# Start-up of the fused gated cross-attention and FFN kernel: split first loads, tensor-engine warm-up, early activation-table touch and a reordered prologue

A Trainium2 kernel in Tile, reviewed for correctness before it was run.

## The reference

~~~python
import numpy as np
import jax
import jax.numpy as jnp
def _softmax(x, axis=-1):
    return jax.nn.softmax(x, axis=axis)
def _gelu(x):
    return jax.nn.gelu(x, approximate=True)
def _silu(x):
    return jax.nn.silu(x)
def _sigmoid(x):
    return jax.nn.sigmoid(x)
def _layernorm(x, axis=-1, eps=1e-05):
    m = jnp.mean(x, axis=axis, keepdims=True)
    v = jnp.var(x, axis=axis, keepdims=True)
    return (x - m) / jnp.sqrt(v + eps)
def _scatter_add(tgt, idx, src, axis=0):
    return tgt.at[idx].add(src)
def _segment_sum(src, seg, n):
    return jax.ops.segment_sum(src, seg, n)
kernel_name = 'mk_flamingo_gated_d1_seqx_r8_e848cc'
def setup_inputs(seed: int=0):
    np.random.seed(seed)
    _w = jnp.asarray
    def _rec_inputs():
        import jax
        import jax.numpy as jnp
        _rk = jax.random.key(seed)
        x = 4.136e-05 + 0.9999 * jax.random.normal(jax.random.fold_in(_rk, 1), (32, 128, 128), jnp.float32)
        _lenS = 128 - jax.random.randint(jax.random.fold_in(_rk, 7), (32,), 0, max(1, 128 // 4) + 1, jnp.int32)
        _lenS2 = 128 - jax.random.randint(jax.random.fold_in(_rk, 8), (32,), 0, max(1, 128 // 4) + 1, jnp.int32)
        _ctx_2048P = jax.random.normal(jax.random.fold_in(_rk, 11), (32, 16, 256), jnp.float32)
        _ctx_2048c = jax.random.dirichlet(jax.random.fold_in(_rk, 511), 0.3 * jnp.ones((16,), jnp.float32), (32, 128))
        _ctx_2048t = jnp.einsum('bsk,bkd->bsd', _ctx_2048c, _ctx_2048P)
        _ctx_2048t = _ctx_2048t * jax.lax.rsqrt(jnp.mean(jnp.square(_ctx_2048t)) + 1e-12) * 0.953939
        ctx_2048 = -0.000392918 + 0.999932 * (_ctx_2048t + 0.3 * jax.random.normal(jax.random.fold_in(_rk, 611), (32, 128, 256), jnp.float32))
        itok_Bx1_68_817 = jax.random.randint(jax.random.fold_in(_rk, 12), (32, 1), 68, 818, jnp.int32)
        _g = jax.random.normal(jax.random.fold_in(_rk, 9001), (2, 1), jnp.float32)
        _g = jnp.sign(_g) * jnp.maximum(jnp.abs(_g), 1.0) + (_g == 0) * 1.0
        g_xattn = _g[0]
        g_ffn = _g[1]
        return (x, ctx_2048, itok_Bx1_68_817, g_xattn, g_ffn)
    x, ctx_2048, itok_Bx1_68_817, g_xattn, g_ffn = _rec_inputs()
    def _L0_xattn_setup():
        import jax, jax.numpy as jnp
        import numpy as np
        UNITS = 128
        NUM_HEADS = 16
        MASK_VALUE = -1000000000000.0
        def _split_heads(x, n):
            B, S, D = x.shape
            return x.reshape(B, S, n, D // n).transpose(0, 2, 1, 3)
        key = jax.random.key(seed)
        k1, k2, k3, k4 = jax.random.split(key, 4)
        B, S = (8, 128)
        memory = jax.random.normal(k1, (B, S, 2 * UNITS), dtype=jnp.float32)
        query = jax.random.normal(k2, (B, S, UNITS), dtype=jnp.float32)
        b = jax.random.normal(k3, (S,), dtype=jnp.float32)
        seq_len = jax.random.randint(k4, (B, 1), 0, S, dtype=jnp.int32)
        return {'memory': memory, 'query': query, 'b': b, 'seq_len': seq_len}
    _L0_xattn_all = _L0_xattn_setup()
    _L0_xattn_in = {k: v for k, v in _L0_xattn_all.items() if k in ('b',)}
    del _L0_xattn_all
    def _L0_ffn_setup():
        import jax, jax.numpy as jnp
        import numpy as np
        B, S, D_MODEL, D_FF, E, R, TOP_K = (4, 256, 128, 512, 8, 16, 2)
        key = jax.random.key(seed)
        ks = jax.random.split(key, 9)
        sd = 1.0 / np.sqrt(D_MODEL)
        return {'hidden_states': jax.random.normal(ks[0], (B, S, D_MODEL), jnp.float32), 'wi': jax.random.normal(ks[1], (D_FF, D_MODEL), jnp.float32) * sd, 'bi': jax.random.normal(ks[2], (D_FF,), jnp.float32) * 0.01, 'wo': jax.random.normal(ks[3], (D_MODEL, D_FF), jnp.float32) * (1.0 / np.sqrt(D_FF)), 'bo': jax.random.normal(ks[4], (D_MODEL,), jnp.float32) * 0.01, 'lora_A': jax.random.normal(ks[5], (E, R, D_MODEL), jnp.float32) * sd, 'lora_B': jax.random.normal(ks[6], (E, D_FF, R), jnp.float32) * 0.02, 'gate_w': jax.random.normal(ks[7], (E, D_MODEL), jnp.float32) * sd, 'gate_b': jax.random.normal(ks[8], (E,), jnp.float32) * 0.01}
    _L0_ffn_all = _L0_ffn_setup()
    _L0_ffn_in = {k: v for k, v in _L0_ffn_all.items() if k in ('wi', 'bi', 'wo', 'bo', 'lora_A', 'lora_B', 'gate_w', 'gate_b')}
    del _L0_ffn_all
    return {'x': x, 'ctx_2048': ctx_2048, 'itok_Bx1_68_817': itok_Bx1_68_817, 'g_xattn': g_xattn, 'g_ffn': g_ffn, 'L0_xattn_b': _L0_xattn_in['b'], 'L0_ffn_wi': _L0_ffn_in['wi'], 'L0_ffn_bi': _L0_ffn_in['bi'], 'L0_ffn_wo': _L0_ffn_in['wo'], 'L0_ffn_bo': _L0_ffn_in['bo'], 'L0_ffn_lora_A': _L0_ffn_in['lora_A'], 'L0_ffn_lora_B': _L0_ffn_in['lora_B'], 'L0_ffn_gate_w': _L0_ffn_in['gate_w'], 'L0_ffn_gate_b': _L0_ffn_in['gate_b']}
def reference(x, ctx_2048, itok_Bx1_68_817, g_xattn, g_ffn, L0_xattn_b, L0_ffn_wi, L0_ffn_bi, L0_ffn_wo, L0_ffn_bo, L0_ffn_lora_A, L0_ffn_lora_B, L0_ffn_gate_w, L0_ffn_gate_b):
    import jax
    import jax.numpy as jnp
    def _L0_xattn_ref(memory, query, b, seq_len):
        import jax, jax.numpy as jnp
        import numpy as np
        UNITS = 128
        NUM_HEADS = 16
        MASK_VALUE = -1000000000000.0
        def _split_heads(x, n):
            B, S, D = x.shape
            return x.reshape(B, S, n, D // n).transpose(0, 2, 1, 3)
        B, S, _ = query.shape
        dh = UNITS // NUM_HEADS
        k_mem, v_mem = jnp.split(memory, 2, axis=2)
        Q = _split_heads(query, NUM_HEADS) * dh ** (-0.5)
        Kh = _split_heads(k_mem, NUM_HEADS)
        Vh = _split_heads(v_mem, NUM_HEADS)
        logits = jnp.einsum('bhqd,bhkd->bhqk', Q, Kh) + b
        valid = (jnp.arange(S)[None, :] < seq_len[:, 0:1]).astype(jnp.float32)
        logits = logits + MASK_VALUE * (1.0 - valid)[:, None, None, :]
        weights = jax.nn.softmax(logits, axis=-1)
        out = jnp.einsum('bhqk,bhkd->bhqd', weights, Vh)
        return out.transpose(0, 2, 1, 3).reshape(B, S, UNITS)
    def _L0_ffn_ref(hidden_states, wi, bi, wo, bo, lora_A, lora_B, gate_w, gate_b):
        import jax, jax.numpy as jnp
        import numpy as np
        B, S, D_MODEL, D_FF, E, R, TOP_K = (4, 256, 128, 512, 8, 16, 2)
        logits = jnp.einsum('bsd,ed->bse', hidden_states, gate_w) + gate_b
        scores = jax.nn.softmax(logits, axis=-1)
        top_v, top_i = jax.lax.top_k(scores, TOP_K)
        val_sum = top_v.sum(axis=-1)
        out = jnp.zeros_like(hidden_states)
        for e in range(E):
            count = (top_i == e).sum(axis=-1).astype(hidden_states.dtype)
            gate = count * val_sum
            inter = jnp.einsum('bsd,fd->bsf', hidden_states, wi) + bi + jnp.einsum('bsr,fr->bsf', jnp.einsum('bsd,rd->bsr', hidden_states, lora_A[e]), lora_B[e])
            h = jax.nn.relu(inter)
            expert_out = jnp.einsum('bsf,df->bsd', h, wo) + bo
            out = out + gate[..., None] * expert_out
        return out
    x = x + jnp.tanh(g_xattn[0]) * _L0_xattn_ref(ctx_2048, _layernorm(x, axis=-1), L0_xattn_b, itok_Bx1_68_817)
    x = x + jnp.tanh(g_ffn[0]) * _L0_ffn_ref(_layernorm(x, axis=-1), L0_ffn_wi, L0_ffn_bi, L0_ffn_wo, L0_ffn_bo, L0_ffn_lora_A, L0_ffn_lora_B, L0_ffn_gate_w, L0_ffn_gate_b)
    return x
_drawn_inputs = setup_inputs
def setup_inputs(seed=0):
    import zlib
    import numpy as np
    out = dict(_drawn_inputs(seed))
    spreads = {}
    factors = {'L0_ffn_bi': 8.0, 'L0_ffn_bo': 6.976, 'L0_ffn_gate_b': 8.0}
    for name, (base, spread) in spreads.items():
        noise = np.random.default_rng([zlib.crc32(name.encode()), seed]).standard_normal(out[name].shape)
        drawn = base * np.exp(spread * noise) if base else spread * noise
        out[name] = jnp.asarray(drawn.astype(out[name].dtype))
    for name, factor in factors.items():
        out[name] = (out[name] * factor).astype(out[name].dtype)
    return out
~~~

## The kernel before

This version passed the check below.

~~~python
from contextlib import ExitStack
import concourse.bass as bass
import concourse.tile as tile
from concourse import mybir
from concourse._compat import with_exitstack
from concourse.masks import make_identity
FP = mybir.dt.float32
I32 = mybir.dt.int32
AF = mybir.ActivationFunctionType
ALU = mybir.AluOpType
AX = mybir.AxisListType
P = 128
B, S, D = 32, 128, 128
H, DH = 16, 8
HS = 16
NS = 4
HB = 2
HH = NS * HB
GB = 4
NGRP = B // GB
E, R, DFF = 8, 16, 512
NFC = DFF // P
EPS = 1e-5
MASK_VALUE = -1.0e12
FP_MIN = 2.0**-126
PLAN = [
    [
        ("logits", 0), ("moments0",), ("relu", 2, 0), ("attend0", 0), ("bias", 2, 2), ("again",),
        ("second", 2, 0), ("turn",), ("bias", 2, 3), ("second", 2, 1), ("max", 0), ("common", 2, 2),
        ("sum", 2, 0), ("own", 2, 2), ("exp", 1),
    ],
    [
        ("logits", 1), ("attended",), ("queries", 0), ("common", 2, 3), ("turned",), ("sum", 2, 1),
        ("normalise",), ("relu", 2, 2), ("queries", 1), ("max", 1), ("result",), ("residual",),
        ("exp", 0), ("second", 2, 2), ("moments1",), ("keys",), ("group_values", -1),
        ("attend1", 1),
    ],
    [
        ("logits", 0), ("max", 0), ("own", 2, 3), ("exp", 1), ("attend0", 0), ("relu", 2, 3),
        ("again",), ("attended",), ("scale", 1), ("turn",), ("queries", 0), ("second", 2, 3),
        ("token", 1, 1), ("token", 1, 0), ("moments0",), ("sum", 2, 3), ("sum", 2, 2), ("turned",),
    ],
    [
        ("logits", 1), ("result",), ("queries", 1), ("out", 2, 0), ("token", 1, 2), ("token", 1, 3),
        ("max", 1), ("bias", 2, 1), ("result_out", 2, 0), ("tokens", 1), ("exp", 0), ("residual",),
        ("moments1",), ("attend1", 1), ("keys",), ("normalise",),
    ],
    [
        ("logits", 0), ("attend0", 0), ("tokens_sb", 1), ("max", 0), ("exp", 1), ("again",),
        ("turn",), ("moments0",), ("attended",), ("project", 1, 1), ("gates", 1, 1),
        ("project", 1, 0), ("gates", 1, 0), ("turned",), ("project_sb", 1, 1), ("normalise",),
        ("out", 2, 1), ("scores", 1), ("result_out", 2, 1), ("exps", 1), ("keys",), ("queries", 0),
        ("softmax", 1),
    ],
    [
        ("logits", 1), ("attend1", 1), ("max", 1), ("queries", 1), ("choice", 1, 0), ("result",),
        ("out", 2, 2), ("residual",), ("exp", 0), ("project_sb", 1, 0), ("moments1",),
        ("common", 1, 1), ("result_out", 2, 2),
    ],
    [
        ("logits", 0), ("max", 0), ("again",), ("exp", 1), ("masked", 1, 0), ("turn",),
        ("moments0",), ("turned",), ("choice", 1, 1), ("attend0", 0), ("features", 1, 0),
        ("features_sb", 1, 0), ("common", 1, 0), ("masked", 1, 1), ("keys",), ("attended",),
        ("queries", 0), ("own", 1, 0), ("group_keys", -2), ("result",),
    ],
    [
        ("logits", 1), ("normalise",), ("attend1", 1), ("features", 1, 1), ("residual",),
        ("moments1",), ("exp", 0), ("weight", 1), ("features_sb", 1, 1), ("own", 1, 1),
        ("relu", 1, 1), ("max", 1), ("bias", 1, 0), ("out", 2, 3), ("queries", 1),
        ("result_out", 2, 3),
    ],
]
END = [
    ("attend0", 0), ("bias", 2, 3), ("relu", 2, 0), ("attended",), ("result",), ("residual",),
    ("second", 2, 1), ("moments1",), ("second", 2, 0), ("common", 2, 2), ("scale", 1),
    ("own", 2, 2), ("token", 1, 1), ("sum", 2, 0), ("token", 1, 0), ("token", 1, 3), ("relu", 2, 2),
    ("common", 2, 3), ("token", 1, 2), ("own", 2, 3), ("sum", 2, 1), ("second", 2, 2),
    ("tokens", 1), ("relu", 2, 3), ("tokens_sb", 1), ("sum", 2, 2), ("second", 2, 3),
    ("project", 1, 1), ("sum", 2, 3), ("gates", 1, 1), ("project", 1, 0), ("bias", 2, 1),
    ("gates", 1, 0), ("common", 1, 1), ("out", 2, 0), ("project_sb", 1, 0), ("bias", 2, 2),
    ("scores", 1), ("exps", 1), ("softmax", 1), ("common", 1, 0), ("out", 2, 1),
    ("project_sb", 1, 1), ("choice", 1, 0), ("masked", 1, 0), ("choice", 1, 1),
    ("result_out", 2, 0), ("masked", 1, 1), ("common", 1, 3), ("weight", 1), ("bias", 1, 3),
    ("features", 1, 0), ("common", 1, 2), ("features_sb", 1, 0), ("own", 1, 0),
    ("result_out", 2, 1), ("features", 1, 1), ("bias", 1, 0), ("out", 2, 2), ("result_out", 2, 2),
    ("own", 1, 2), ("out", 2, 3), ("relu", 1, 2), ("relu", 1, 0), ("own", 1, 1),
    ("features_sb", 1, 1), ("own", 1, 3), ("relu", 1, 1), ("second", 1, 2), ("relu", 1, 3),
    ("second", 1, 0), ("second", 1, 1), ("sum", 1, 2), ("bias", 1, 2), ("sum", 1, 0),
    ("second", 1, 3), ("sum", 1, 1), ("result_out", 2, 3), ("sum", 1, 3), ("out", 1, 1),
    ("bias", 1, 1), ("out", 1, 0), ("result_out", 1, 0), ("out", 1, 2), ("result_out", 1, 1),
    ("out", 1, 3), ("result_out", 1, 2), ("result_out", 1, 3),
]
@with_exitstack
def gated_cross_block_kernel(
    ctx: ExitStack,
    tc: tile.TileContext,
    x: bass.AP,
    ctx_kv: bass.AP,
    seq_len: bass.AP,
    g_xattn: bass.AP,
    g_ffn: bass.AP,
    b_row: bass.AP,
    b_col: bass.AP,
    wi_t: bass.AP,
    bi_c: bass.AP,
    wo_t: bass.AP,
    bo: bass.AP,
    a_t: bass.AP,
    b_t: bass.AP,
    gate_t: bass.AP,
    gate_b: bass.AP,
    out: bass.AP,
):
    nc = tc.nc
    const = ctx.enter_context(tc.tile_pool(name="const", bufs=1))
    xin = ctx.enter_context(tc.tile_pool(name="xin", bufs=5))
    kin = ctx.enter_context(tc.tile_pool(name="kin", bufs=4))
    grp = ctx.enter_context(tc.tile_pool(name="grp", bufs=3))
    bat = ctx.enter_context(tc.tile_pool(name="bat", bufs=3))
    ep = ctx.enter_context(tc.tile_pool(name="ep", bufs=3))
    ffp = ctx.enter_context(tc.tile_pool(name="ffp", bufs=2))
    ps_lg = ctx.enter_context(tc.tile_pool(name="ps_lg", bufs=1, space=bass.MemoryType.PSUM))
    ps_lt = ctx.enter_context(tc.tile_pool(name="ps_lt", bufs=1, space=bass.MemoryType.PSUM))
    ps_av = ctx.enter_context(tc.tile_pool(name="ps_av", bufs=1, space=bass.MemoryType.PSUM))
    ps_sm = ctx.enter_context(tc.tile_pool(name="ps_sm", bufs=3, space=bass.MemoryType.PSUM))
    ctx.enter_context(tc.manual_schedule())
    shared = ps_av.tile([P, 2, 2, P], FP, name="shared")
    def small(shape, name):
        return ps_sm.tile(shape, FP, tag="sm", name=name)
    loaded = {}
    def load(g, keys=nc.sync):
        bs = slice(g * GB, (g + 1) * GB)
        xg = xin.tile([P, GB, D], FP, tag="xg", name=f"xg{g}")
        nc.sync.dma_start(out=xg, in_=x[bs].rearrange("b s d -> s b d"))
        kg = kin.tile([P, GB, D], FP, tag="kg", name=f"kg{g}")
        keys.dma_start(out=kg, in_=ctx_kv[bs, :, 0:D].rearrange("b s d -> s b d"))
        vg = kin.tile([P, GB, D], FP, tag="vg", name=f"vg{g}")
        nc.sync.dma_start(out=vg, in_=ctx_kv[bs, :, D : 2 * D].rearrange("b s d -> s b d"))
        loaded[g] = (xg, kg, vg)
    load(0, nc.scalar)
    len_i = const.tile([P, B], I32, name="len_i")
    nc.scalar.dma_start(out=len_i, in_=seq_len.to_broadcast([P, B]))
    b_key = const.tile([P, 1], FP, name="b_key")
    nc.scalar.dma_start(out=b_key, in_=b_col)
    gates = const.tile([P, 2], FP, name="gates")
    nc.scalar.dma_start(out=gates[:, 0:1], in_=g_xattn.to_broadcast([P, 1]))
    nc.scalar.dma_start(out=gates[:, 1:2], in_=g_ffn.to_broadcast([P, 1]))
    ident = const.tile([P, P], FP, name="ident")
    make_identity(nc, ident)
    nhalf = const.tile([P, GB], FP, name="nhalf")
    nc.vector.memset(nhalf, -0.5)
    kidx = const.tile([P, E], FP, name="kidx")
    nc.gpsimd.iota(kidx, [[1, E]], base=0, channel_multiplier=0, allow_small_or_imprecise_dtypes=True)
    pidx_i = const.tile([P, 1], I32, name="pidx_i")
    nc.gpsimd.iota(pidx_i, [[1, 1]], base=0, channel_multiplier=1)
    row_i = const.tile([P, 1], I32, name="row_i")
    nc.vector.tensor_scalar(row_i, pidx_i, 31, None, ALU.bitwise_and)
    row = const.tile([P, 1], FP, name="row")
    nc.vector.tensor_copy(row, row_i)
    pidx = const.tile([P, 1], FP, name="pidx")
    nc.vector.tensor_copy(pidx, pidx_i)
    head_mask = const.tile([P, HB], FP, name="head_mask")
    nc.vector.tensor_scalar(head_mask[:, 0:1], row, float(HS), None, ALU.is_lt)
    nc.vector.tensor_scalar(head_mask[:, 1:2], row, float(HS), None, ALU.is_ge)
    rev = const.tile([P, E], FP, name="rev")
    nc.vector.tensor_scalar(rev, kidx, -1.0, float(E), ALU.mult, ALU.add)
    qpads, kpads, values = [], [], []
    for i in range(2):
        kpads.append(const.tile([P, GB, H, HS], FP, name=f"kpad{i}"))
        qpads.append(const.tile([P, GB, H, HS], FP, name=f"qpad{i}"))
        values.append(const.tile([P, GB, H, 32], FP, name=f"values{i}"))
    def blank_keys(engine, i):
        engine.memset(kpads[i], 0.0)
        engine.memset(kpads[i].rearrange("p b h c -> p (b h) c")[:, :, DH], 1.0)
    def blank_queries(engine, i):
        engine.memset(qpads[i], 0.0)
        engine.memset(qpads[i].rearrange("p b h c -> p (b h) c")[:, :, DH + 1], 1.0)
    def blank_values(engine, i):
        engine.memset(values[i], 0.0)
        for odd in range(2):
            at = odd * (DH + 1) + DH
            engine.memset(
                values[i].rearrange("p b (h o) e -> p (b h) o e", o=2)[:, :, odd, at : at + 1], 1.0
            )
    blank_keys(nc.gpsimd, 0)
    blank_queries(nc.vector, 0)
    blank_values(nc.vector, 0)
    tg = const.tile([P, 2], FP, name="tg")
    nc.scalar.activation(tg, gates, AF.Tanh)
    len_f = const.tile([P, B], FP, name="len_f")
    some = const.tile([P, B], FP, name="some")
    bias_key = const.tile([P, B], FP, name="bias_key")
    load(1)
    wi_sb = const.tile([P, DFF], FP, name="wi_sb")
    nc.sync.dma_start(out=wi_sb, in_=wi_t)
    wo_sb = const.tile([P, NFC, D], FP, name="wo_sb")
    nc.sync.dma_start(out=wo_sb, in_=wo_t.rearrange("(c p) d -> p c d", p=P))
    ag_sb = const.tile([P, E * R + E], FP, name="ag_sb")
    nc.sync.dma_start(out=ag_sb[:, 0 : E * R], in_=a_t)
    nc.sync.dma_start(out=ag_sb[:, E * R :], in_=gate_t)
    bt_sb = const.tile([P, DFF], FP, name="bt_sb")
    nc.sync.dma_start(out=bt_sb, in_=b_t)
    gb_rep = const.tile([P, E], FP, name="gb_rep")
    nc.sync.dma_start(out=gb_rep, in_=gate_b.to_broadcast([P, E]))
    bi_sb = const.tile([P, NFC], FP, name="bi_sb")
    nc.sync.dma_start(out=bi_sb, in_=bi_c)
    nbi = const.tile([P, NFC], FP, name="nbi")
    bi_rep = const.tile([P, NFC, P], FP, name="bi_rep")
    bo2 = const.tile([P, D], FP, name="bo2")
    nc.sync.dma_start(out=bo2, in_=bo.to_broadcast([P, D]))
    load(2)
    def scale_and_shift(mv, times, flag, name):
        ve = grp.tile([P, GB], FP, tag="ve", name=f"ve_{name}")
        nc.gpsimd.tensor_scalar(ve, mv[:, :, 1], EPS, times, ALU.add, ALU.mult)
        nm = grp.tile([P, GB], FP, tag="nm", name=f"nm_{name}")
        nc.gpsimd.tensor_scalar(nm, mv[:, :, 0], -1.0, 1.0, ALU.mult, ALU.mult)
        rs = grp.tile([P, GB], FP, tag="rs_" + name[:2], name=f"rs_{name}")
        nc.gpsimd.tensor_tensor(rs, ve, nhalf, ALU.pow)
        if flag is not None:
            nc.gpsimd.tensor_tensor(rs, rs, flag, ALU.mult)
        sh = grp.tile([P, GB], FP, tag="sh_" + name[:2], name=f"sh_{name}")
        nc.gpsimd.tensor_tensor(sh, nm, rs, ALU.mult)
        return rs, sh
    def moments(src, mv, i, name):
        st = bat.tile([P, 6], FP, tag="st", name=f"st_{name}")
        nc.vector.bn_stats(st, src)
        nc.vector.bn_aggr(mv[:, i, :], st)
    group = {}
    batch = {}
    def query_moments(n):
        g, i = divmod(n, GB)
        if i == 0:
            xg, kg, vg = loaded[g]
            mv = grp.tile([P, GB, 2], FP, tag="mv1", name=f"mv1_{g}")
            group[g] = dict(xg=xg, kg=kg, vg=vg, mv=mv, q=qpads[g % 2], k=kpads[g % 2], v=values[g % 2])
        moments(group[g]["xg"][:, i, :], group[g]["mv"], i, f"a{n}")
    def lengths():
        nc.vector.tensor_copy(len_f, len_i)
        nc.vector.tensor_scalar(some, len_f, 0.0, None, ALU.is_gt)
        nc.vector.tensor_scalar(bias_key, len_f, pidx, MASK_VALUE, ALU.is_le, ALU.mult)
        nc.vector.tensor_scalar(bias_key, bias_key, b_key, None, ALU.add)
        nc.vector.tensor_tensor(bias_key, bias_key, some, ALU.mult)
    def group_keys(g):
        G = group[g]
        nc.gpsimd.tensor_copy(
            G["k"].rearrange("p b h c -> p (b h) c")[:, :, 0:DH],
            G["kg"].rearrange("p b (h e) -> p (b h) e", e=DH),
        )
        G["rs"], G["sh"] = scale_and_shift(
            G["mv"], float(DH), some[:, g * GB : (g + 1) * GB], f"q_{g}"
        )
        nc.gpsimd.tensor_copy(
            G["k"][:, :, :, DH + 1],
            bias_key[:, g * GB : (g + 1) * GB].unsqueeze(2).to_broadcast([P, GB, H]),
        )
        if g > 1:
            nc.gpsimd.memset(G["q"].rearrange("p b h c -> p (b h) c")[:, :, DH], 0.0)
    def group_values(g):
        G = group[g]
        v = G["v"].rearrange("p b (h o) e -> p (b h) (o e)", o=2)
        step = 32 + DH + 1
        for odd in range(2):
            nc.gpsimd.tensor_scalar(
                v[:, :, odd * step : odd * step + DH],
                G["vg"].rearrange("p b (h o e) -> p (b h) o e", o=2, e=DH)[:, :, odd, :],
                tg[:, 0:1], 1.0, ALU.mult, ALU.mult,
            )
        x1 = grp.tile([P, GB, D], FP, tag="x1", name=f"x1_{g}")
        mv2 = grp.tile([P, GB, 2], FP, tag="mv2", name=f"mv2_{g}")
        G.update(x1=x1, mv2=mv2)
    def normalise(n):
        g, i = divmod(n, GB)
        G = group[g]
        nc.scalar.activation(
            G["q"][:, i, :, 0:DH], G["xg"][:, i, :].rearrange("p (h e) -> p h e", e=DH),
            AF.Identity, scale=G["rs"][:, i : i + 1], bias=G["sh"][:, i : i + 1],
        )
    def half_of(t, i, c):
        return t[:, i, c * HH : (c + 1) * HH, :].rearrange("p h c -> p (h c)")
    def spread(engine, dst, src):
        engine.tensor_tensor(
            dst,
            src.unsqueeze(2).to_broadcast([P, 2, HB, P]),
            head_mask.unsqueeze(1).unsqueeze(3).to_broadcast([P, 2, HB, P]),
            ALU.mult,
        )
    def turn(n):
        g, i = divmod(n, GB)
        G = group[g]
        pt = small([P, 4, P], f"pt{n}")
        for s, t in enumerate((G["k"], G["q"])):
            for c in range(2):
                nc.tensor.transpose(pt[:, 2 * s + c, :], half_of(t, i, c), ident)
        batch[n] = dict(pt=pt)
    def turned(n):
        T = batch[n]
        kq = bat.tile([P, 4, P], FP, tag="kq", name=f"kq{n}", bufs=5)
        nc.scalar.copy(kq, T.pop("pt"))
        T["kq"] = kq
    def keys_by_head(n):
        ks = bat.tile([P, 2, HB, P], FP, tag="ks", name=f"ks{n}")
        spread(nc.gpsimd, ks, batch[n]["kq"][:, 0:2, :])
        batch[n]["ks"] = ks
    def by_strip(dst, lhs, rhs, half):
        return [
            [
                lambda r=slice(32 * s, 32 * s + 32), d=dst[:, s % 2, c], c=c: nc.tensor.matmul(
                    d, lhsT=lhs[r, c, :], rhs=rhs[r, c], start=True, stop=True
                )
                for c in range(2)
            ]
            for s in (2 * half, 2 * half + 1)
        ]
    def logits(n, half):
        T = batch[n]
        pool, tag = (ps_lt, "lt") if n < 2 and half == 1 else (ps_lg, "lg")
        lg = pool.tile([P, 2, 2, HB, S], FP, tag=tag, name=f"lg{n}_{half}")
        T["lg", half] = lg
        return by_strip(lg, T["kq"][:, 2:4, :], T["ks"], half)
    def maxima(n, half):
        g, i = divmod(n, GB)
        lg = batch[n].pop(("lg", half))
        nc.vector.tensor_reduce(
            group[g]["q"][:, i, :, DH].rearrange("p (c s j) -> p s c j", c=2, s=NS)[
                :, 2 * half : 2 * half + 2
            ],
            lg, AX.X, ALU.max, negate=True,
        )
    def turn_again(n):
        g, i = divmod(n, GB)
        for c in range(2):
            nc.tensor.transpose(shared[:, 1, c, :], half_of(group[g]["q"], i, c), ident)
    def queries_by_head(n, head):
        if head == 0:
            batch[n]["qs"] = bat.tile([P, 2, HB, P], FP, tag="qs", name=f"qs{n}")
            nc.scalar.mul(batch[n]["qs"][:, :, 0, :], shared[:, 1], head_mask[:, 0:1])
        else:
            nc.vector.tensor_scalar(
                batch[n]["qs"][:, :, 1, :], shared[:, 1], head_mask[:, 1:2], None, ALU.mult
            )
    def weights(n, half):
        T = batch[n]
        lt = ps_lt.tile([P, 2, 2, HB, P], FP, tag="lt", name=f"lt{n}_{half}")
        T["lt", half] = lt
        return by_strip(lt, T["kq"][:, 0:2, :], T["qs"], half)
    def products(t, half):
        strips = logits(t + 2, half) if inside(t + 2) else []
        strips += weights(t, 1 - half) if inside(t) else []
        for ms in zip(*strips):
            for m in ms:
                m()
    def exponentials(n, half):
        lt = batch[n].pop(("lt", half))
        e = ep.tile([P, HH, P], FP, tag="e", name=f"e{n}_{half}")
        nc.scalar.activation(e, lt.rearrange("p s c j q -> p (s c j) q"), AF.Exp)
        batch[n]["e", half] = e
    def attend(n, half):
        g, i = divmod(n, GB)
        e = batch[n].pop(("e", half))
        for odd in range(2):
            for j in range(HH // 2):
                s, c = 2 * half + j // 2, j % 2
                nc.tensor.matmul(
                    shared[32 * j : 32 * j + 32, 0, half, :],
                    lhsT=group[g]["v"][:, i, HH * c + HB * s + odd, :], rhs=e[:, 2 * j + odd, :],
                    start=(odd == 0), stop=(odd == 1),
                )
    def attended(n):
        avs = bat.tile([P, 2, P], FP, tag="avs", name=f"avs{n}")
        nc.scalar.copy(avs, shared[:, 0])
        batch[n]["avs"] = avs
    def turn_result(n):
        avt = small([P, 4, P], f"avt{n}")
        for half in range(2):
            nc.tensor.transpose(
                avt[:, 0:2, 64 * half : 64 * half + 64].rearrange("p c (s e) -> p s c e", e=32),
                batch[n]["avs"][:, half, :], ident,
            )
        batch[n]["avt"] = avt
    def residual(n):
        g, i = divmod(n, GB)
        G = group[g]
        avt = batch.pop(n)["avt"]
        av = avt[:, 0:2, :].rearrange("p c (j e) -> p (c j) e", e=32)[:, :, 0 : 2 * DH + 2]
        av = av.rearrange("p h (o e) -> p h o e", o=2)
        rd = bat.tile([P, H // 2, 2], FP, tag="rd", name=f"rd{n}")
        nc.vector.reciprocal(rd, av[:, :, :, DH])
        at = avt[:, 2, :]
        nc.vector.tensor_tensor(
            at.rearrange("p (h o e) -> p h o e", o=2, e=DH),
            av[:, :, :, 0:DH], rd.unsqueeze(3).to_broadcast([P, H // 2, 2, DH]), ALU.mult,
        )
        nc.vector.tensor_tensor(G["x1"][:, i, :], at, G["xg"][:, i, :], ALU.add)
    def residual_moments(n):
        g, i = divmod(n, GB)
        moments(group[g]["x1"][:, i, :], group[g]["mv2"], i, f"b{n}")
    def output_bias():
        nc.scalar.mul(nbi, bi_sb, -1.0)
        nc.scalar.copy(bi_rep, bi_sb.unsqueeze(2).to_broadcast([P, NFC, P]))
        pb = small([P, D], "pb")
        for c in range(NFC):
            nc.tensor.matmul(
                pb, lhsT=bi_rep[:, c, :], rhs=wo_sb[:, c, :], start=(c == 0), stop=(c == NFC - 1)
            )
        nc.vector.scalar_tensor_tensor(bo2, bo2, 2.0, pb, ALU.mult, ALU.add)
    def ffn_scale(g):
        G = group[g]
        G["rs2"], G["sh2"] = scale_and_shift(G["mv2"], 1.0, None, f"f_{g}")
        G["x2"] = ffp.tile([P, GB, D], FP, tag="x2", name=f"x2_{g}")
    def ffn_token(g, i):
        G = group[g]
        nc.scalar.activation(
            G["x2"][:, i, :], G["x1"][:, i, :], AF.Identity,
            scale=G["rs2"][:, i : i + 1], bias=G["sh2"][:, i : i + 1],
        )
    def ffn_turn(g):
        G = group[g]
        G["px"] = small([P, GB, P], f"px{g}")
        for i in range(GB):
            nc.tensor.transpose(G["px"][:, i, :], G["x2"][:, i, :], ident)
    def ffn_turned(g):
        G = group[g]
        G["xt"] = ffp.tile([P, GB, P], FP, tag="xt", name=f"xt{g}")
        nc.scalar.copy(G["xt"], G.pop("px"))
        G["z"] = ffp.tile([P, GB, E * R], FP, tag="z", name=f"z{g}")
        G["sc"] = grp.tile([P, GB, E], FP, tag="sc", name=f"sc_{g}")
    def ffn_project(g, part):
        G = group[g]
        pz = small([P, 2, E * R + E], f"pz{g}_{part}")
        for k in range(2):
            nc.tensor.matmul(
                pz[:, k, :], lhsT=G["xt"][:, 2 * part + k, :], rhs=ag_sb, start=True, stop=True
            )
        G["pz", part] = pz
    def ffn_gate_logits(g, part):
        G = group[g]
        nc.vector.tensor_tensor(
            G["sc"][:, 2 * part : 2 * part + 2, :], G["pz", part][:, :, E * R :],
            gb_rep.unsqueeze(1).to_broadcast([P, 2, E]), ALU.add,
        )
    def ffn_projected(g, part):
        G = group[g]
        nc.scalar.copy(G["z"][:, 2 * part : 2 * part + 2, :], G["pz", part][:, :, 0 : E * R])
    def over_e(t):
        return t.unsqueeze(2).to_broadcast([P, GB, E])
    def wide(tag, g):
        return grp.tile([P, GB, E], FP, tag=tag, name=f"{tag}_{g}")
    def thin(tag, g):
        return grp.tile([P, GB], FP, tag=tag, name=f"{tag}_{g}")
    def ffn_scores(g):
        sc = group[g]["sc"]
        mx = thin("mx", g)
        nc.vector.tensor_reduce(mx, sc, AX.X, ALU.max)
        nc.vector.tensor_tensor(sc, sc, over_e(mx), ALU.subtract)
    def ffn_exp(g):
        nc.scalar.activation(group[g]["sc"], group[g]["sc"], AF.Exp)
    def ffn_softmax(g):
        sc = group[g]["sc"]
        sm = thin("sm", g)
        nc.vector.tensor_reduce(sm, sc, AX.X, ALU.add)
        nc.vector.reciprocal(sm, sm)
        nc.vector.tensor_tensor(sc, sc, over_e(sm), ALU.mult)
        nc.vector.scalar_tensor_tensor(sc, sc, FP_MIN, sc, ALU.is_ge, ALU.mult)
    def ffn_choice(g, k):
        G = group[g]
        sc = G["sc"]
        v, c, hot = thin(f"v{k}", g), thin(f"c{k}", g), wide(f"hot{k}", g)
        nc.vector.tensor_reduce(v, sc, AX.X, ALU.max)
        nc.vector.tensor_tensor(hot, sc, over_e(v), ALU.is_equal)
        nc.vector.tensor_tensor(hot, hot, rev.unsqueeze(1).to_broadcast([P, GB, E]), ALU.mult)
        nc.vector.tensor_reduce(c, hot, AX.X, ALU.max)
        nc.vector.tensor_tensor(hot, hot, over_e(c), ALU.is_equal)
        G[f"v{k}"], G[f"hot{k}"] = v, hot
        if k == 0:
            nc.vector.scalar_tensor_tensor(sc, hot, -2.0, sc, ALU.mult, ALU.add)
        else:
            nc.vector.tensor_tensor(hot, hot, G["hot0"], ALU.subtract)
    def ffn_gate(g):
        G = group[g]
        w = thin("w", g)
        nc.gpsimd.tensor_tensor(w, G["v0"], G["v1"], ALU.add)
        nc.gpsimd.tensor_scalar(w, w, tg[:, 1:2], 1.0, ALU.mult, ALU.mult)
        G["w"] = w
    def ffn_bias(g, i):
        G = group[g]
        wb = bat.tile([P, D], FP, tag="wb", name=f"wb{g}_{i}")
        nc.gpsimd.tensor_scalar(wb, bo2, G["w"][:, i : i + 1], 1.0, ALU.mult, ALU.mult)
        nc.gpsimd.tensor_tensor(G["x1"][:, i, :], G["x1"][:, i, :], wb, ALU.add)
    def ffn_masked(g, k):
        G = group[g]
        zm = ffp.tile([P, GB, E * R], FP, tag=f"zm{k}", name=f"zm{g}_{k}")
        nc.gpsimd.tensor_tensor(
            zm.rearrange("p b (e r) -> p (b e) r", r=R),
            G["z"].rearrange("p b (e r) -> p (b e) r", r=R),
            G[f"hot{k}"].rearrange("p b e -> p (b e)").unsqueeze(2).to_broadcast([P, GB * E, R]),
            ALU.mult,
        )
        G["zm", k] = zm
    def ffn_features(g, k):
        G = group[g]
        pzt = small([P, GB, P], f"pzt{g}_{k}")
        for i in range(GB):
            nc.tensor.transpose(pzt[:, i, :], G["zm", k][:, i, :], ident)
        G["pzt", k] = pzt
    def ffn_featured(g, k):
        G = group[g]
        G["zt", k] = ffp.tile([P, GB, P], FP, tag=f"zt{k}", name=f"zt{g}_{k}")
        nc.scalar.copy(G["zt", k], G.pop(("pzt", k)))
        if k == 0:
            G["h"] = ffp.tile([P, NFC, GB * P], FP, tag="h", name=f"h{g}")
    def hidden(ph, weights, c, rows, **flags):
        nc.tensor.matmul(
            ph, lhsT=weights[:, c * P : (c + 1) * P], rhs=rows.rearrange("p b t -> p (b t)"), **flags
        )
    def ffn_common(g, c):
        if g < NGRP - 1:
            ph = small([P, GB * P], f"ph{g}_{c}")
        elif c == 0:
            ph = ps_lg.tile([P, 2, GB * P], FP, tag="lg", name=f"ph{g}_lg")
            group[g]["ph", 3] = ph[:, 1, :]
            ph = ph[:, 0, :]
        elif c == 1:
            ph = ps_lt.tile([P, 2, GB * P], FP, tag="lt", name=f"ph{g}_lt")[:, 0, :]
        elif c == 2:
            ph = shared.rearrange("p a c q -> p (a c q)")
        else:
            ph = group[g]["ph", 3]
        hidden(ph, wi_sb, c, group[g]["xt"], start=True, stop=False)
        group[g]["ph", c] = ph
    def ffn_own(g, c):
        G = group[g]
        hidden(G["ph", c], bt_sb, c, G["zt", 0], start=False, stop=True)
    def ffn_relu(g, c):
        G = group[g]
        r = ffp.tile([P, GB * P], FP, tag="r0", name=f"r{g}_{c}_0", bufs=4)
        nc.scalar.activation(r, G["ph", c], AF.Relu, bias=bi_sb[:, c : c + 1])
        G["r", c] = r
    def ffn_second(g, c):
        G = group[g]
        hidden(G["ph", c], bt_sb, c, G["zt", 1], start=False, stop=True, skip_group_check=True)
    def ffn_sum(g, c):
        G = group[g]
        nc.vector.scalar_tensor_tensor(
            G["h"][:, c, :], G.pop(("ph", c)), nbi[:, c : c + 1], G.pop(("r", c)), ALU.max, ALU.add
        )
    def ffn_out(g, i):
        G = group[g]
        po = small([P, D], f"po{g}_{i}")
        for c in range(NFC):
            nc.tensor.matmul(
                po, lhsT=G["h"][:, c, i * P : (i + 1) * P], rhs=wo_sb[:, c, :],
                start=(c == 0), stop=(c == NFC - 1),
            )
        G["po", i] = po
    def ffn_result(g, i):
        G = group[g]
        if i == 0:
            G["y"] = ffp.tile([P, GB, D], FP, tag="y", name=f"y{g}")
        nc.vector.scalar_tensor_tensor(
            G["y"][:, i, :], G.pop(("po", i)), G["w"][:, i : i + 1], G["x1"][:, i, :],
            ALU.mult, ALU.add,
        )
        if g == NGRP - 1:
            nc.sync.dma_start(out=out[g * GB + i], in_=G["y"][:, i, :])
        elif i == GB - 1:
            nc.sync.dma_start(out=out[g * GB : (g + 1) * GB].rearrange("b s d -> s b d"), in_=G["y"])
    def inside(n):
        return 0 <= n < B
    batch_steps = dict(
        logits=(products, None), exp=(exponentials, 0), max=(maxima, 2), attend0=(attend, -1),
        attend1=(attend, 0), attended=(attended, -1), normalise=(normalise, 4), turn=(turn, 3),
        turned=(turned, 3), keys=(keys_by_head, 3), again=(turn_again, 1),
        queries=(queries_by_head, 1), result=(turn_result, -1), residual=(residual, -1),
        moments1=(residual_moments, -1), moments0=(query_moments, 2 * GB),
    )
    group_steps = dict(
        group_keys=group_keys, group_values=group_values, scale=ffn_scale, token=ffn_token,
        tokens=ffn_turn, tokens_sb=ffn_turned, project=ffn_project, gates=ffn_gate_logits,
        project_sb=ffn_projected, scores=ffn_scores, exps=ffn_exp, softmax=ffn_softmax,
        choice=ffn_choice, masked=ffn_masked, weight=ffn_gate, bias=ffn_bias,
        features=ffn_features, features_sb=ffn_featured, common=ffn_common, own=ffn_own,
        relu=ffn_relu, second=ffn_second, sum=ffn_sum, out=ffn_out, result_out=ffn_result,
    )
    def step(t, name, *args):
        if name in batch_steps:
            do, ahead = batch_steps[name]
            if ahead is None:
                do(t, *args)
            elif inside(t + ahead):
                do(t + ahead, *args)
        else:
            back, *args = args
            g = t // GB - back
            if 0 <= g < NGRP:
                group_steps[name](g, *args)
    for i in range(GB):
        query_moments(i)
    lengths()
    group_keys(0)
    blank_queries(nc.vector, 1)
    blank_keys(nc.vector, 1)
    for t in range(-GB, B):
        r = t % GB
        if r == 0 and 3 <= t // GB + 3 < NGRP:
            load(t // GB + 3)
        for half in range(2):
            for what in PLAN[2 * r + half]:
                step(t, *what)
        if t == -1:
            blank_values(nc.gpsimd, 1)
        if t == 3:
            output_bias()
    for what in END:
        step(B, *what)
def kernel(**inputs):
    import numpy as _np
    import concourse.bacc as _bacc
    import concourse.tile as _tile
    from concourse import mybir as _mybir
    from concourse.bass_utils import run_bass_kernel_spmd as _run
    a = {k: _np.asarray(v) for k, v in inputs.items()}
    ins = {
        "x": a["x"],
        "ctx": a["ctx_2048"],
        "seq_len": a["itok_Bx1_68_817"].reshape(1, B),
        "g_xattn": a["g_xattn"].reshape(1, 1),
        "g_ffn": a["g_ffn"].reshape(1, 1),
        "b_row": a["L0_xattn_b"].reshape(1, S),
        "b_col": a["L0_xattn_b"].reshape(S, 1),
        "wi_t": a["L0_ffn_wi"].T,
        "bi_c": a["L0_ffn_bi"].reshape(NFC, P).T,
        "wo_t": a["L0_ffn_wo"].T,
        "bo": a["L0_ffn_bo"].reshape(1, D),
        "a_t": a["L0_ffn_lora_A"].reshape(E * R, D).T,
        "b_t": a["L0_ffn_lora_B"].transpose(0, 2, 1).reshape(E * R, DFF),
        "gate_t": a["L0_ffn_gate_w"].T,
        "gate_b": a["L0_ffn_gate_b"].reshape(1, E),
    }
    nc = _bacc.Bacc("TRN2", target_bir_lowering=False, num_devices=1)
    arrays, args = {}, []
    for name, v in ins.items():
        v = _np.ascontiguousarray(v)
        arrays[f"in_{name}_dram"] = v
        args.append(nc.dram_tensor(f"in_{name}_dram", v.shape, _mybir.dt.from_np(v.dtype), kind="ExternalInput").ap())
    args.append(nc.dram_tensor("out_0_dram", (B, S, D), FP, kind="ExternalOutput").ap())
    with _tile.TileContext(nc) as tc:
        gated_cross_block_kernel(tc, *args)
    r = _run(nc, [arrays], core_ids=[0])
    return r.results[0]["out_0_dram"]
~~~

## The change

The change shortens the time before the first batch's attention can start. Batch 0's x and keys are loaded ahead of the rest of group 0, and the key copy and layer-norm scales of group 0 are computed in two parts. While the loads are in flight, 18 matmuls on a zero tile bring the tensor engine up to speed, and a Tanh on a constant brings the activation table in. The real Tanh of the two gates and the blanking of the first value buffer move later, off the critical start.

~~~diff
--- before.py
+++ after.py
@@ -14,8 +14,9 @@
 H, DH = 16, 8
 HS = 16
 NS = 4
 HB = 2
+NIDLE = 18
 HH = NS * HB
 GB = 4
 NGRP = B // GB
 E, R, DFF = 8, 16, 512
@@ -127,29 +128,43 @@
     shared = ps_av.tile([P, 2, 2, P], FP, name="shared")
     def small(shape, name):
         return ps_sm.tile(shape, FP, tag="sm", name=name)
     loaded = {}
-    def load(g, keys=nc.sync):
-        bs = slice(g * GB, (g + 1) * GB)
-        xg = xin.tile([P, GB, D], FP, tag="xg", name=f"xg{g}")
-        nc.sync.dma_start(out=xg, in_=x[bs].rearrange("b s d -> s b d"))
-        kg = kin.tile([P, GB, D], FP, tag="kg", name=f"kg{g}")
-        keys.dma_start(out=kg, in_=ctx_kv[bs, :, 0:D].rearrange("b s d -> s b d"))
-        vg = kin.tile([P, GB, D], FP, tag="vg", name=f"vg{g}")
-        nc.sync.dma_start(out=vg, in_=ctx_kv[bs, :, D : 2 * D].rearrange("b s d -> s b d"))
-        loaded[g] = (xg, kg, vg)
-    load(0, nc.scalar)
+    def load(g, first=None):
+        if first is not False:
+            xg = xin.tile([P, GB, D], FP, tag="xg", name=f"xg{g}")
+            kg = kin.tile([P, GB, D], FP, tag="kg", name=f"kg{g}")
+            vg = kin.tile([P, GB, D], FP, tag="vg", name=f"vg{g}")
+            loaded[g] = (xg, kg, vg)
+        xg, kg, vg = loaded[g]
+        part = {None: slice(0, GB), True: slice(0, 1), False: slice(1, GB)}[first]
+        bs = slice(g * GB + part.start, g * GB + part.stop)
+        nc.sync.dma_start(out=xg[:, part, :], in_=x[bs].rearrange("b s d -> s b d"))
+        keys = nc.scalar if first is False else nc.sync
+        keys.dma_start(out=kg[:, part, :], in_=ctx_kv[bs, :, 0:D].rearrange("b s d -> s b d"))
+        if first is not True:
+            bs = slice(g * GB, (g + 1) * GB)
+            nc.sync.dma_start(out=vg, in_=ctx_kv[bs, :, D : 2 * D].rearrange("b s d -> s b d"))
     len_i = const.tile([P, B], I32, name="len_i")
     nc.scalar.dma_start(out=len_i, in_=seq_len.to_broadcast([P, B]))
     b_key = const.tile([P, 1], FP, name="b_key")
     nc.scalar.dma_start(out=b_key, in_=b_col)
+    load(0, True)
+    load(0, False)
     gates = const.tile([P, 2], FP, name="gates")
     nc.scalar.dma_start(out=gates[:, 0:1], in_=g_xattn.to_broadcast([P, 1]))
     nc.scalar.dma_start(out=gates[:, 1:2], in_=g_ffn.to_broadcast([P, 1]))
+    idle = const.tile([P, P], FP, name="idle")
+    nc.vector.memset(idle, 0.0)
     ident = const.tile([P, P], FP, name="ident")
     make_identity(nc, ident)
     nhalf = const.tile([P, GB], FP, name="nhalf")
     nc.vector.memset(nhalf, -0.5)
+    busy = small([P, P], "busy")
+    for _ in range(NIDLE):
+        nc.tensor.matmul(busy, lhsT=idle, rhs=idle, start=True, stop=True)
+    tg = const.tile([P, 2], FP, name="tg")
+    nc.scalar.activation(tg, nhalf[:, 0:2], AF.Tanh)
     kidx = const.tile([P, E], FP, name="kidx")
     nc.gpsimd.iota(kidx, [[1, E]], base=0, channel_multiplier=0, allow_small_or_imprecise_dtypes=True)
     pidx_i = const.tile([P, 1], I32, name="pidx_i")
     nc.gpsimd.iota(pidx_i, [[1, 1]], base=0, channel_multiplier=1)
@@ -183,11 +198,8 @@
                 values[i].rearrange("p b (h o) e -> p (b h) o e", o=2)[:, :, odd, at : at + 1], 1.0
             )
     blank_keys(nc.gpsimd, 0)
     blank_queries(nc.vector, 0)
-    blank_values(nc.vector, 0)
-    tg = const.tile([P, 2], FP, name="tg")
-    nc.scalar.activation(tg, gates, AF.Tanh)
     len_f = const.tile([P, B], FP, name="len_f")
     some = const.tile([P, B], FP, name="some")
     bias_key = const.tile([P, B], FP, name="bias_key")
     load(1)
@@ -208,19 +220,20 @@
     bi_rep = const.tile([P, NFC, P], FP, name="bi_rep")
     bo2 = const.tile([P, D], FP, name="bo2")
     nc.sync.dma_start(out=bo2, in_=bo.to_broadcast([P, D]))
     load(2)
-    def scale_and_shift(mv, times, flag, name):
+    def scale_and_shift(mv, times, flag, name, parts=(slice(0, GB),)):
         ve = grp.tile([P, GB], FP, tag="ve", name=f"ve_{name}")
-        nc.gpsimd.tensor_scalar(ve, mv[:, :, 1], EPS, times, ALU.add, ALU.mult)
         nm = grp.tile([P, GB], FP, tag="nm", name=f"nm_{name}")
-        nc.gpsimd.tensor_scalar(nm, mv[:, :, 0], -1.0, 1.0, ALU.mult, ALU.mult)
         rs = grp.tile([P, GB], FP, tag="rs_" + name[:2], name=f"rs_{name}")
-        nc.gpsimd.tensor_tensor(rs, ve, nhalf, ALU.pow)
-        if flag is not None:
-            nc.gpsimd.tensor_tensor(rs, rs, flag, ALU.mult)
         sh = grp.tile([P, GB], FP, tag="sh_" + name[:2], name=f"sh_{name}")
-        nc.gpsimd.tensor_tensor(sh, nm, rs, ALU.mult)
+        for p in parts:
+            nc.gpsimd.tensor_scalar(ve[:, p], mv[:, p, 1], EPS, times, ALU.add, ALU.mult)
+            nc.gpsimd.tensor_scalar(nm[:, p], mv[:, p, 0], -1.0, 1.0, ALU.mult, ALU.mult)
+            nc.gpsimd.tensor_tensor(rs[:, p], ve[:, p], nhalf[:, p], ALU.pow)
+            if flag is not None:
+                nc.gpsimd.tensor_tensor(rs[:, p], rs[:, p], flag[:, p], ALU.mult)
+            nc.gpsimd.tensor_tensor(sh[:, p], nm[:, p], rs[:, p], ALU.mult)
         return rs, sh
     def moments(src, mv, i, name):
         st = bat.tile([P, 6], FP, tag="st", name=f"st_{name}")
         nc.vector.bn_stats(st, src)
@@ -241,14 +254,16 @@
         nc.vector.tensor_scalar(bias_key, bias_key, b_key, None, ALU.add)
         nc.vector.tensor_tensor(bias_key, bias_key, some, ALU.mult)
     def group_keys(g):
         G = group[g]
-        nc.gpsimd.tensor_copy(
-            G["k"].rearrange("p b h c -> p (b h) c")[:, :, 0:DH],
-            G["kg"].rearrange("p b (h e) -> p (b h) e", e=DH),
-        )
+        parts = (slice(0, 1), slice(1, GB)) if g == 0 else (slice(0, GB),)
+        for p in parts:
+            nc.gpsimd.tensor_copy(
+                G["k"][:, p].rearrange("p b h c -> p (b h) c")[:, :, 0:DH],
+                G["kg"][:, p].rearrange("p b (h e) -> p (b h) e", e=DH),
+            )
         G["rs"], G["sh"] = scale_and_shift(
-            G["mv"], float(DH), some[:, g * GB : (g + 1) * GB], f"q_{g}"
+            G["mv"], float(DH), some[:, g * GB : (g + 1) * GB], f"q_{g}", parts
         )
         nc.gpsimd.tensor_copy(
             G["k"][:, :, :, DH + 1],
             bias_key[:, g * GB : (g + 1) * GB].unsqueeze(2).to_broadcast([P, GB, H]),
@@ -592,12 +607,14 @@
             back, *args = args
             g = t // GB - back
             if 0 <= g < NGRP:
                 group_steps[name](g, *args)
-    for i in range(GB):
+    query_moments(0)
+    lengths()
+    for i in range(1, GB):
         query_moments(i)
-    lengths()
     group_keys(0)
+    blank_values(nc.vector, 0)
     blank_queries(nc.vector, 1)
     blank_keys(nc.vector, 1)
     for t in range(-GB, B):
         r = t % GB
@@ -605,8 +622,10 @@
             load(t // GB + 3)
         for half in range(2):
             for what in PLAN[2 * r + half]:
                 step(t, *what)
+        if t == -3:
+            nc.scalar.activation(tg, gates, AF.Tanh)
         if t == -1:
             blank_values(nc.gpsimd, 1)
         if t == 3:
             output_bias()
~~~

## The check

The check is the build for the chip, then a run in the instruction-level simulator with its race detector on. The run must end, and the outputs must be finite and agree with the reference within bounds. The ways it can end:

A. it passes
B. a data race: two accesses to the same memory (SBUF, PSUM or DRAM) that nothing orders, a PSUM bank conflict among them
C. a semaphore race: a wait that different increments can meet, or an increment or clear that is not ordered with a wait and can change what the wait sees
D. deadlock or hang: instructions wait on each other for ever, whether the build finds the cycle, the simulator stops, or the run times out
E. NaN or inf turns up in an output or on the way
F. wrong values: finite, but they differ from the reference by more than the check allows
G. a read of memory that was never written or still holds another tile's data, or an access out of bounds
H. the build refuses the kernel: no space, an operand or instruction that the hardware rules do not allow, or a check of the builder such as low-precision accumulation
I. the chip stops the program with an error

## The review, before the run

**Split loads.** `load(0, True)` creates the three tiles and fills `xg[:, 0:1]` and `kg[:, 0:1]`. `load(0, False)` takes them back from `loaded[g]` and fills rows 1 to 3 and the whole of `vg`. The slices `g * GB + part.start` to `g * GB + part.stop` match the destinations, so every byte is written once. With `first=None` the behaviour is as before. `xin` and `kin` counts do not change.

**Warm-up matmuls.** `busy` takes one of the three `sm` slots. All 18 writes are on the tensor engine, each with `start=True, stop=True`, and nothing reads the result. `idle` is memset first. The next `sm` tile is `pt0`, written at t = -3, and `busy` holds only one of the three slots, so a slot is free. No bank is shared with another engine at that time, and no cycle over slots arises.

**Parts in `group_keys(0)`.** The slices 0:1 and 1:4 cover `ve`, `nm`, `rs`, `sh` and the key columns completely. `flag[:, p]` indexes the already cut `some[:, 0:4]` correctly. `lengths()` runs after `query_moments(0)` and before `group_keys(0)`, so `some` and `bias_key` are written before use.

**`blank_values(nc.vector, 0)`.** It now follows `group_keys(0)` but still precedes the loop, so it comes before `group_values(0)` writes into `values[0]`. Dependency tracking orders Vector before GpSimd on that tile.

**`tg`.** This place deserves the least trust. The tile now has two writers. The first is `nc.scalar.activation(tg, nhalf[:, 0:2], AF.Tanh)`, which puts tanh(-0.5) = -0.462 in both columns. The second is `nc.scalar.activation(tg, gates, AF.Tanh)` under `if t == -3`, emitted after all steps of that trip.

The readers are `group_values`, through `tg[:, 0:1]`, and `ffn_gate`, through `tg[:, 1:2]`. The only plan entry for `group_values` is `("group_values", -1)` in `PLAN[1]`, which is r = 0, half = 1.

The loop starts at t = -4, where `t % GB` is 0 and `t // GB` is -1. `step` computes `g = t // GB - back` = -1 + 1 = 0, which passes `0 <= g < NGRP`. So `group_values(0)` is emitted in trip -4, one trip before the real Tanh.

Tile keeps program order between conflicting accesses to one tile. The GpSimd read sees the first write, and the second Tanh waits for that read as write-after-read. The order is therefore well defined, with no race and no unwritten read, but the value is the placeholder. The previous version wrote the real Tanh before the loop.

**Size of the error.** Group 0's values are scaled by -0.462 instead of tanh(g_xattn). The set-up forces |g| >= 1, so the right factor has magnitude at least 0.762. The factor is off by at least 0.30 if g is negative and at least 1.22 if it is positive.

The attention output is an average of roughly unit-variance values, so x1 of batches 0 to 3 moves by about a tenth or more. The second layer norm, the top-2 routing and the FFN then work on the wrong x1. One eighth of the output is plainly wrong but finite.

Groups 1 to 7 call `group_values` at t = 0, 4, … and read the right gate. `ffn_gate(0)` first runs at t = 7, also after the real Tanh.

**Other risks.** On ScalarE the late Tanh waits for the gates DMA and for GpSimd's `group_values(0)`, which needs `vg` and the blanked buffer. Neither depends on that Tanh, so there is no deadlock. Tanh shares `exp_and_others` with Exp, according to the Trainium skill's "ScalarE: Activation LUTs" page, so one table load serves both. No NaN source was added.

Chances: A 4%, B 1%, C 0.5%, D 1.5%, E 0.5%, F 90%, G 1%, H 1%, I 0.5%.

Forecast: F

## The result

The version gave wrong values.

~~~text
output 0 (32, 128, 128): relative error 2.215e-01 (under 2e-2 is asked for); farthest at (3, 33, 61): -4.707061767578125 for -0.5084699392318726
~~~

## The repair

A later version passed the same check. Against the failing version:

~~~diff
--- before.py
+++ after.py
@@ -221,19 +221,20 @@
     bo2 = const.tile([P, D], FP, name="bo2")
     nc.sync.dma_start(out=bo2, in_=bo.to_broadcast([P, D]))
     load(2)
-    def scale_and_shift(mv, times, flag, name, parts=(slice(0, GB),)):
-        ve = grp.tile([P, GB], FP, tag="ve", name=f"ve_{name}")
-        nm = grp.tile([P, GB], FP, tag="nm", name=f"nm_{name}")
-        rs = grp.tile([P, GB], FP, tag="rs_" + name[:2], name=f"rs_{name}")
-        sh = grp.tile([P, GB], FP, tag="sh_" + name[:2], name=f"sh_{name}")
-        for p in parts:
-            nc.gpsimd.tensor_scalar(ve[:, p], mv[:, p, 1], EPS, times, ALU.add, ALU.mult)
-            nc.gpsimd.tensor_scalar(nm[:, p], mv[:, p, 0], -1.0, 1.0, ALU.mult, ALU.mult)
-            nc.gpsimd.tensor_tensor(rs[:, p], ve[:, p], nhalf[:, p], ALU.pow)
-            if flag is not None:
-                nc.gpsimd.tensor_tensor(rs[:, p], rs[:, p], flag[:, p], ALU.mult)
-            nc.gpsimd.tensor_tensor(sh[:, p], nm[:, p], rs[:, p], ALU.mult)
-        return rs, sh
+    def scale_and_shift(mv, times, flag, name, p=slice(0, GB), made=None):
+        made = {} if made is None else made
+        if p.start == 0:
+            for t in ("ve", "nm", "rs", "sh"):
+                tag = t if t in ("ve", "nm") else f"{t}_{name[:2]}"
+                made[t] = grp.tile([P, GB], FP, tag=tag, name=f"{t}_{name}")
+        ve, nm, rs, sh = (made[t][:, p] for t in ("ve", "nm", "rs", "sh"))
+        nc.gpsimd.tensor_scalar(ve, mv[:, p, 1], EPS, times, ALU.add, ALU.mult)
+        nc.gpsimd.tensor_scalar(nm, mv[:, p, 0], -1.0, 1.0, ALU.mult, ALU.mult)
+        nc.gpsimd.tensor_tensor(rs, ve, nhalf[:, p], ALU.pow)
+        if flag is not None:
+            nc.gpsimd.tensor_tensor(rs, rs, flag[:, p], ALU.mult)
+        nc.gpsimd.tensor_tensor(sh, nm, rs, ALU.mult)
+        return made["rs"], made["sh"]
     def moments(src, mv, i, name):
         st = bat.tile([P, 6], FP, tag="st", name=f"st_{name}")
         nc.vector.bn_stats(st, src)
@@ -261,13 +262,12 @@
                 G["k"][:, p].rearrange("p b h c -> p (b h) c")[:, :, 0:DH],
                 G["kg"][:, p].rearrange("p b (h e) -> p (b h) e", e=DH),
             )
-        G["rs"], G["sh"] = scale_and_shift(
-            G["mv"], float(DH), some[:, g * GB : (g + 1) * GB], f"q_{g}", parts
-        )
-        nc.gpsimd.tensor_copy(
-            G["k"][:, :, :, DH + 1],
-            bias_key[:, g * GB : (g + 1) * GB].unsqueeze(2).to_broadcast([P, GB, H]),
-        )
+            n = slice(g * GB + p.start, g * GB + p.stop)
+            nc.gpsimd.tensor_copy(
+                G["k"][:, p, :, DH + 1],
+                bias_key[:, n].unsqueeze(2).to_broadcast([P, p.stop - p.start, H]),
+            )
+            scale_and_shift(G["mv"], float(DH), some[:, g * GB : (g + 1) * GB], f"q_{g}", p, G)
         if g > 1:
             nc.gpsimd.memset(G["q"].rearrange("p b h c -> p (b h) c")[:, :, DH], 0.0)
     def group_values(g):
@@ -579,6 +579,9 @@
             nc.sync.dma_start(out=out[g * GB + i], in_=G["y"][:, i, :])
         elif i == GB - 1:
             nc.sync.dma_start(out=out[g * GB : (g + 1) * GB].rearrange("b s d -> s b d"), in_=G["y"])
+    def later_values(g):
+        if g > 0:
+            group_values(g)
     def inside(n):
         return 0 <= n < B
     batch_steps = dict(
@@ -589,7 +592,7 @@
         moments1=(residual_moments, -1), moments0=(query_moments, 2 * GB),
     )
     group_steps = dict(
-        group_keys=group_keys, group_values=group_values, scale=ffn_scale, token=ffn_token,
+        group_keys=group_keys, group_values=later_values, scale=ffn_scale, token=ffn_token,
         tokens=ffn_turn, tokens_sb=ffn_turned, project=ffn_project, gates=ffn_gate_logits,
         project_sb=ffn_projected, scores=ffn_scores, exps=ffn_exp, softmax=ffn_softmax,
         choice=ffn_choice, masked=ffn_masked, weight=ffn_gate, bias=ffn_bias,
@@ -625,6 +628,7 @@
                 step(t, *what)
         if t == -3:
             nc.scalar.activation(tg, gates, AF.Tanh)
+            group_values(0)
         if t == -1:
             blank_values(nc.gpsimd, 1)
         if t == 3:
~~~

## Which parts matter

Each of these was run through the same check:

- only the part of the repair at lines 582 to 582 (from `def inside(n):`) of the failing version: gave wrong values, as before
- only the part of the repair at lines 628 to 628 (from `if t == -1:`) of the failing version: passed the check

## Why

**Fault.** The change gives the tile `tg` two writers. Before the loop, `nc.scalar.activation(tg, nhalf[:, 0:2], AF.Tanh)` puts tanh(-0.5), about -0.462, in both columns. The real gates arrive through `nc.scalar.activation(tg, gates, AF.Tanh)` under `if t == -3:`, after all plan steps of that trip.

**Order of events.** The loop is `for t in range(-GB, B)`, so its first trip is t = -4, where `r = t % GB` is 0. That trip runs `PLAN[0]` and `PLAN[1]`, and `PLAN[1]` holds `("group_values", -1)`. In `step`, `g = t // GB - back` is -1 + 1 = 0, which passes `0 <= g < NGRP`.

So `group_values(0)` is emitted in trip -4, one trip before the real Tanh. It multiplies group 0's values by `tg[:, 0:1]`, which still holds the placeholder. Tile keeps the program's order between these conflicting accesses: the read follows the first write, and the second Tanh waits for that read. Nothing is unordered or unwritten, so neither the race detector nor the NaN fill has anything to report.

**Arithmetic.** The inputs force |g| >= 1, so the right factor has magnitude at least tanh(1), about 0.762. Using -0.462 is wrong by at least about 0.30 for a negative gate and by at least about 1.22 for a positive one.

The error enters `x1` of batches 0 to 3 through `residual`, and then the second layer norm, the routing and the FFN. The farthest element, `(3, 33, 61)`, is in batch 3, which fits. Groups 1 to 7 run `group_values` at t = 0, 4 and so on, after the real Tanh. The other reader, `ffn_gate`, first runs for group 0 at t = 7.

**Repair.** The line that cures it is `group_values(0)`, added directly after the real Tanh. The run with only that part passed. In that run the plan still calls `group_values(0)` in trip -4, so the values are written twice. The second write replaces the wrong ones before the first reader, `attend(0, 1)`, which is `attend1` in trip 0. The first call's `x1` and `mv2` are dropped by `G.update` before anything writes them. This removes the wrong data rather than hiding it from the check.

`later_values`, with its entry in `group_steps`, drops the early call, so group 0's values are built once. The definition alone gave wrong values as before, because nothing calls it. The definition and the changed entry together, without the new call, were not run. By the code, group 0 would then never get its `x1`.

The rewrite of `scale_and_shift` and the new order inside `group_keys` have nothing to do with the fault. The failing version's own split form of both stands unchanged in the run that passed.

**Not settled.** The sign and size of the drawn `g_xattn` are not printed. Nor is it shown whether the jump from -0.508 to -4.707 comes from a changed top-2 choice or from the FFN as a whole. The message does not break the 2.215e-01 down by batch.

## On a chip

The chip would return the same wrong batches 0 to 3, because the order is properly enforced and the value read is simply the placeholder. This rests on the code; no chip run is shown.

## The review in hindsight

The forecast and the cause were right. The deciding step was to put numbers into `step` for the first trip: "`step` computes `g = t // GB - back` = -1 + 1 = 0", so `group_values(0)` falls in trip -4 while the new Tanh stands in trip -3. The review then asked what the read would see, not merely whether it was ordered, and so separated a wrong value from a race or an unwritten read.

It also cleared the second column by counting that `ffn_gate(0)` first runs at t = 7. The remark that `x1` "moves by about a tenth or more" was a rough estimate. The step from a wrong factor to an error beyond the bound leaned on it; the result shows the bound exceeded but does not print `x1`. The farthest element, in batch 3, agrees with the claim that group 0 is the damaged one.

## What to carry to other kernels

When a change moves the write of a constant into a software-pipelined loop, compute the first trip in which each reader is emitted, negative prologue trips included, and compare it with the trip of the write. A placeholder written early to the same tile turns what would have been an unwritten read into a finite wrong value that neither the race detector nor the NaN fill reports, so that in a run it is left to the comparison with the reference. Writing a warm-up result to a scratch tile of its own keeps the two apart. That accesses are ordered shows that they do not race, not that a read sees the intended write.
